# A change to a kernel

A Trainium2 kernel in raw Bass. Each change is traced through the code before it is run; then its result is given, and at the end why.

## The inputs

From the reference program:

~~~python
kernel_name = 'mk_prb_d4_jaxref_r8_629be7'
~~~

The reference program's inputs, by name, type and shape:

~~~text
L0_attn_x: float32 [4, 256, 512]
L0_attn_wq: float32 [512, 512]
L0_attn_wk: float32 [512, 512]
L0_attn_wv: float32 [512, 512]
L0_attn_wo: float32 [512, 512]
L0_ffn_gate_qweight: int32 [64, 1376]
L0_ffn_gate_scales: float32 [4, 1376]
L0_ffn_gate_qzeros: int32 [4, 172]
L0_ffn_gate_g_idx: int32 [512]
L0_ffn_up_qweight: int32 [64, 1376]
L0_ffn_up_scales: float32 [4, 1376]
L0_ffn_up_qzeros: int32 [4, 172]
L0_ffn_up_g_idx: int32 [512]
L0_ffn_down_qweight: int32 [172, 512]
L0_ffn_down_scales: float32 [10, 512]
L0_ffn_down_qzeros: int32 [10, 64]
L0_ffn_down_g_idx: int32 [1376]
L1_attn_w_qkv: float32 [768, 512]
L1_attn_b_qkv: float32 [768]
L1_attn_w_o: float32 [512, 512]
L1_attn_b_o: float32 [512]
L1_ffn_W_gate: float32 [1376, 512]
L1_ffn_W_up: float32 [1376, 512]
L1_ffn_W_down: float32 [512, 1376]
L2_attn_Wq: float32 [512, 4096]
L2_attn_bq: float32 [4096]
L2_attn_Wk: float32 [512, 4096]
L2_attn_bk: float32 [4096]
L2_attn_Wv: float32 [512, 4096]
L2_attn_bv: float32 [4096]
L2_attn_Wo: float32 [4096, 512]
L2_attn_bo: float32 [512]
L2_attn_gq: float32 [4096]
L2_attn_gk: float32 [4096]
L2_ffn_w1: float32 [1376, 512]
L2_ffn_w3: float32 [1376, 512]
L2_ffn_w2: float32 [512, 1376]
L2_ffn_lora_A1: float32 [16, 512]
L2_ffn_lora_B1: float32 [1376, 16]
L2_ffn_lora_A3: float32 [16, 512]
L2_ffn_lora_B3: float32 [1376, 16]
L2_ffn_lora_A2: float32 [16, 1376]
L2_ffn_lora_B2: float32 [512, 16]
L3_attn_wq_w: float32 [512, 512]
L3_attn_wq_b: float32 [512]
L3_attn_wk_w: float32 [16, 512]
L3_attn_wk_b: float32 [16]
L3_attn_wv_w: float32 [16, 512]
L3_attn_wv_b: float32 [16]
L3_attn_wo_w: float32 [512, 512]
L3_attn_wo_b: float32 [512]
L3_ffn_w1: float32 [1792, 512]
L3_ffn_w1_scale: float32 [14, 4]
L3_ffn_w3: float32 [1792, 512]
L3_ffn_w3_scale: float32 [14, 4]
L3_ffn_w2: float32 [512, 1792]
L3_ffn_w2_scale: float32 [4, 14]
~~~

## The kernel

This version passes the check below. Parts that the changes do not touch are left out, as marked.

~~~python
from contextlib import ExitStack
import numpy as np
import concourse.bass as bass
from concourse import mybir
P = 128
BATCH, SEQ, D = 4, 256, 512
TOK = BATCH * SEQ
HALF = 512
NH = TOK // HALF
KT = D // P
SLOTS = 4
HEADS, HD = 32, 16
HPC = P // HD
QC = HEADS // HPC
VW = HD + 1
KV1 = 8
PACK = 8
# ... lines 18 to 24 left out
RANK = 16
# ... lines 26 to 61 left out
    half = ang[:, np.arange(P) % (HD // 2)].T
# ... lines 63 to 69 left out
class Signal:
    def __init__(self, sem):
        self.sem = sem
        self.count = 1
    def reserve(self, n):
        base = self.count
# ... lines 76 to 82 stand in the diff
        def sb(name, shape, dt=F32):
            return ctx.enter_context(nc.sbuf_tensor(name, shape, dt))
        signals = []
        def sig(name):
            signals.append(Signal(ctx.enter_context(nc.semaphore(name))))
            return signals[-1]
# ... lines 89 to 101 left out
        xT = sb("xT", [P, KT, TOK])
        xn_hi = sb("xn_hi", [P, KT, TOK], F32R)
        xn_lo = sb("xn_lo", [P, KT, TOK], F32R)
# ... lines 105 to 108 left out
        def arena(*tensors):
            with ExitStack() as own:
                made = [own.enter_context(nc.sbuf_tensor(n, s, *(dt or [F32]))) for n, s, *dt in tensors]
            assert nc.sbuf_base == arena_at
            return made
        F11, F14 = -(-F0 // P), F3 // P
        x_nat, = arena(("x_nat", [P, TOK // P, D]))
        cen, sq, inv = arena(("cen", [P, KT, TOK]), ("sq", [P, KT, TOK]), ("inv", [P, TOK]))
        ROWS_DOWN = slice(64, 64 + GROUPS_DOWN)
        h0_hi, h0_lo, sgf0, hot, hot_d, packed, zero, scale, deq = arena(
            ("h0_hi", [P, F11, TOK], F32R), ("h0_lo", [P, F11, TOK], F32R), ("sgf0", [P, 2, NH, HALF]),
            ("hot", [P, F0]), ("hot_d", [P, F0]), ("packed", [P, F0 // PACK], I32),
# ... lines 121 to 129 stand in the diff
            ("at_q", [P, QC, TOK]), ("at_k", [P, QC, TOK]), ("at_v", [P, QC, TOK]),
            ("at_val", [P, TOK // P, QC, HPC, VW]), ("at_km", [P, 2, HPC, SEQ]), ("at_qs", [P, QC, SEQ]),
            ("at_p", [P, 3, 512]), ("at_pt", [P, 2, 512]), ("at_on", [P, 2, 2, P]),
            ("at_lo", [P, QC, TOK], F32R), ("at_small", [P, 64]))
# ... lines 134 to 142 left out
            ("wo_nat", [P, KT, GRP2 * P]), ("wo_hi", [P, KT, GRP2 * P], F32R), ("wo_lo", [P, KT, GRP2 * P], F32R),
            ("small2", [P, 4, 8]))
        bank = [ctx.enter_context(nc.psum_tensor(f"bank{i}", [P, 512], F32)) for i in range(8)]
        turn_bank = [bank[0], bank[1]]
# ... lines 147 to 152 stand in the diff
        cols_in = sig("cols_in")
        adapters_in = sig("adapters_in")
        cleared = sig("cleared")
        loaded = [sig(f"loaded{j}") for j in range(SLOTS)]
# ... lines 157 to 169 left out
        out_read = sig("out_read")
        step_a = sig("step_a")
        step_b = sig("step_b")
        step_c = sig("step_c")
        step_d = sig("step_d")
        step_e = sig("step_e")
# ... lines 176 to 183 left out
        ot_ready = sig("ot_ready")
        ot_hi = sig("ot_hi")
        ot_lo = sig("ot_lo")
        km_made = sig("km_made")
# ... lines 188 to 193 stand in the diff
        sq_done = sig("sq_done")
        raw_done = [sig("raw_q_done"), sig("raw_k_done")]
        ssq_done = sig("ssq_done")
        qk_in = [sig(f"qk_in{j}") for j in range(2)]
# ... lines 198 to 208 left out
        def loop(eng, n, body):
            if n > 2:
                with eng.Fori(0, n) as it:
                    body(it)
# ... lines 213 to 222 stand in the diff
        def join(sp, stage):
            sp.wait_ge(phase, 4 * (STAGES.index(stage) + 1))
        def bcast(ap, n):
            return ap.unsqueeze(1).broadcast_to([ap.shape[0], n, ap.shape[1]])
        def tail_bcast(ap, n):
            return ap.unsqueeze(2).broadcast_to([ap.shape[0], ap.shape[1], n])
        def at(half):
            return slice(half * HALF, (half + 1) * HALF)
# ... lines 231 to 248 left out
        def sp_slot(sp, s, i):
            if isinstance(i, int) and i < SLOTS or s.mode == "direct":
                sp.wait_ge(lo.sem, s.lo0 + before(i, SLOTS))
            elif s.mode == "dequant":
                sp.wait_ge(centred.sem, s.cen0 + before(i, SLOTS))
            else:
                sp.wait_ge(turned.sem, s.turned0 + before(i, SLOTS))
        def pool_scale(pool, s, i, j, w, factors):
            pool.wait_ge(loaded[j].sem, loaded_count(s, i, j))
            v = nat[:, j, 0:w].rearrange("p (k c) -> p k c", c=P)
            nc.gpsimd.tensor_tensor(v, v, tail_bcast(factors, P), ALU.mult).then_inc(scaled.sem, 1)
        def pe_turn(pe, s, i, j, views):
# ... lines 261 to 265 left out
            for k, v in enumerate(views):
                rows, width = v.shape[0], v.free_size()
                mm = nc.tensor.transpose(turn_bank[j % 2][0:width, k * P:k * P + rows], v, ident[0:rows, 0:rows])
            mm.then_inc(turned.sem, 1)
        def pe_spread(pe, s, i, j, g, hots, first, kts, cols):
            pe.wait_ge(dequant.sem, s.deq0 + before(i, 2))
            for k, (kt, rows) in enumerate(kts):
                for b, table in ((turn_bank[j % 2], zero), (bank[6 + j % 2], scale)):
                    n = cols.stop - cols.start if isinstance(cols, slice) else P
                    mm = nc.tensor.matmul(b[0:rows, k * P:k * P + n], hots[g, first + kt * P:first + kt * P + rows],
                                          table[g, cols], start=True, stop=True)
            mm.then_inc(turned.sem, 1)
# ... lines 278 to 301 left out
        def act_hi(act, s, i, j, parts):
            if s.mode == "direct":
                act.wait_ge(loaded[j].sem, loaded_count(s, i, j))
                act.wait_ge(used.sem, s.used0 + before(i, SLOTS))
# ... lines 306 to 313 left out
        def dve_lo(dve, s, i, j, parts):
            dve.wait_ge(hi.sem, s.hi0 + i + 1)
            src = chunk_source(s, j)
# ... lines 317 to 326 stand in the diff
                                              start=first and k == 0 and x == 0,
                                              stop=last and more is None and k == len(rows) - 1 and x == 2)
                if more is not None:
                    mm = nc.tensor.matmul(to[half][:, :], *more(half), start=False, stop=True)
                if last and half == 0:
                    mm.then_inc(half0.sem, 1)
            mm.then_inc(used.sem, 1)
# ... lines 334 to 338 left out
        def xn(k, half):
# ... lines 340 to 343 left out
        def sp_start(sp):
            def get(into, dst, src):
                sp.dma_start(dst, src, allow_slow_non_contiguous=True).then_inc(into.sem, 16)
                into.count += 16
# ... lines 348 to 357 left out
        def sp_columns(sp):
            def get(dst, src):
                sp.dma_start(dst, src, allow_slow_non_contiguous=True).then_inc(cols_in.sem, 16)
                cols_in.count += 16
            b = t["L1_attn_b_qkv"]
            for kv in range(KV1):
                rows = slice(kv * HD, (kv + 1) * HD)
# ... lines 365 to 377 left out
            for n, name in enumerate(("w1", "w3")):
                get(wscale[:, n, :, :], t[f"L3_ffn_{name}_scale"].rearrange("(o n) k -> o n k", o=1)
                    .broadcast_to([P, F14, KT]))
            get(wscale2[:, :, :], t["L3_ffn_w2_scale"].rearrange("(o n) k -> o n k", o=1)
                .broadcast_to([P, KT, F14]))
# ... lines 383 to 398 stand in the diff
                ins = nc.vector.memset(x[:, :], 0.0)
            ins.then_inc(cleared.sem, 1)
            dve.wait_ge(cst_in.sem, cst_in.count)
# ... lines 402 to 416 stand in the diff
            return s
        def pe_end(pe, s):
            for n in range(TOK // P):
                if n >= 2:
                    pe.wait_ge(out_read.sem, s.out0 + n - 1)
                for k in range(KT):
                    mm = nc.tensor.transpose(turn_bank[n % 2][:, k * P:(k + 1) * P],
                                             xT[:, k, n * P:(n + 1) * P], ident)
                mm.then_inc(step_a.sem, 1)
        def dve_end(dve, s):
            for n in range(TOK // P):
                dve.wait_ge(step_a.sem, s.a0 + n + 1)
                nc.vector.tensor_copy(x_nat[:, n, :], turn_bank[n % 2][:, :]).then_inc(out_read.sem, 1)
        def sp_end(sp, s):
            for n in range(TOK // P):
                sp.wait_ge(out_read.sem, s.out0 + n + 1)
                sp.dma_start(out_rows[:, n, :], x_nat[:, n, :]).then_inc(io.sem, 16)
            sp.wait_ge(io.sem, io.count + 16 * (TOK // P))
        def plan_end():
            s = Stage()
            s.out0, s.a0 = out_read.reserve(TOK // P), step_a.reserve(TOK // P)
            return s
# ... lines 439 to 484 stand in the diff
            s.nf, s.width, s.gate, s.up, s.h, s.sg, s.hf = nf, width, gate, up, h, sgf[:, 0], sgf[:, 1]
            s.spread, s.adapters, s.scales = spread, adapters, scales
            s.half00 = half0.reserve(2 * nf)
            s.gate0, s.up0 = gate_read.reserve(2 * nf), up_read.reserve(2 * nf)
# ... lines 489 to 492 left out
        def up_rounds(eng, s, ahead, work, opening, lead=LEAD):
# ... lines 494 to 512 left out
        def sp_up(sp, s, opening=False):
            def load(i, j, ft):
# ... lines 515 to 524 left out
                else:
                    rows = up_cols(s, ft)
                    n = rows.stop - rows.start if isinstance(rows, slice) else P
                    sp.dma_start(nat[0:n, j, :], w[rows, :]).then_inc(loaded[j].sem, 16)
            up_rounds(sp, s, load, lambda i, j, ft: None, opening, LEAD_LOAD)
        def pe_up(pe, s, opening=False):
# ... lines 531 to 536 left out
            def work(i, j, ft):
                pe.wait_ge((gate_read, up_read)[j % 2].sem, (s.gate0, s.up0)[j % 2] + 2 * ft)
                more = None
                if s.adapters:
# ... lines 541 to 547 stand in the diff
                for half in range(NH):
                    if j % 2 == 0:
                        if half == 0:
                            act.wait_ge(half0.sem, s.half00 + i + 1)
                            act.wait_ge(up_read.sem, s.up0 + 2 * ft)
                        else:
                            act.wait_ge(used.sem, s.used0 + i + 1)
                        nc.scalar.activation(s.sg[:, half, :], acc[0][half][:, :], ACT.Silu).then_inc(gate_read.sem, 1)
                    else:
                        act.wait_ge(up_read.sem, s.up0 + 2 * ft + half + 1)
                        nc.scalar.activation(s.h[0][:, bass.ds(ft, 1), at(half)].rearrange("p o c -> p (o c)"),
                                             s.hf[:, half, :], ACT.Copy).then_inc(h_hi_done.sem, 1)
# ... lines 560 to 607 left out
        def sp_proj(sp, s, opening=False):
# ... lines 609 to 613 left out
        def pe_proj(pe, s, opening=False):
# ... lines 615 to 617 left out
                elif s.mode != "direct":
                    pe_turn(pe, s, i, j, c["views"](j))
            def work(i, j, c):
# ... lines 621 to 627 stand in the diff
                eng.wait_ge(half0.sem, s.half00 + tile + 1)
            else:
                eng.wait_ge(used.sem, s.used0 + i + 1)
        def act_proj(act, s, opening=False):
            def work(i, j, c):
                if s.engine != "act" or not c["last"]:
                    return
                for half in range(NH):
# ... lines 636 to 638 left out
                    nc.scalar.activation(dst, acc[c["tile"] % 2][half][0:n, :], ACT.Identity,
                                         bias=0.0 if b is None else b, scale=factor).then_inc(out_read.sem, 1)
            proj_order(s, lambda i, j, c: act_hi(act, s, i, j, c["parts"]), work, opening)
        def dve_proj(dve, s, opening=False):
# ... lines 643 to 646 left out
            def work(i, j, c):
                if s.engine != "dve" or not c["last"]:
                    return
                for half in range(NH):
# ... lines 651 to 657 left out
                    ins.then_inc(out_read.sem, 1)
# ... lines 659 to 663 left out
        def nat_views(n, rows=P, last=P):
# ... lines 665 to 675 left out
        def down_chunks(w, width, scales=None, more=None):
            found = []
            nf = -(-width // P)
            for m in range(-(-w.shape[0] // P)):
                for kts in split_kts(nf):
                    a, b = kts[0] * P, min((kts[-1] + 1) * P, width)
                    last = b - kts[-1] * P
                    n = len(kts)
                    r = min(P, w.shape[0] - m * P)
                    c = dict(loads=[(slot(slice(0, r), slice(0, b - a)), w[m * P:m * P + r, a:b])],
                             parts=whole(n, last), rows=[P] * (n - 1) + [last], views=nat_views(n, last=last),
                             first=a == 0, last=b == width, k0=kts[0], tile=m)
# ... lines 688 to 693 left out
        def packed_down_chunks(w, width):
# ... lines 695 to 697 left out
            for m in range(KT):
                for kts in split_kts(nf):
                    n = len(kts)
                    last = min(P, width - kts[-1] * P)
# ... lines 702 to 712 left out
                    found.append(dict(loads=loads, parts=whole(n, last), rows=[P] * (n - 1) + [last],
                                      kts=[(k, P if k < kts[-1] else last) for k in kts],
                                      cols=slice(m * P, (m + 1) * P), first=kts[0] == 0,
                                      last=kts[-1] == nf - 1, k0=kts[0], tile=m))
            return found
        def dve_tables(dve, s):
            def chain(ins):
                s.count += 1
                ins.then_inc(step_b.sem, 1)
                dve.wait_ge(step_b.sem, s.count)
# ... lines 723 to 752 left out
        def pe_prep(pe, s):
            for n, (x, c, half) in enumerate(s.tiles):
                if n >= 2:
                    pe.wait_ge(step_b.sem, s.b0 + n - 1)
                r = s.rope[2]
                nc.tensor.matmul(turn_bank[n % 2][:, :], cst[:, r:r + P], x[:, c, at(half)], start=True, stop=True)\
                  .then_inc(step_a.sem, 1)
            for n in range(2 * s.n_v):
                if n >= 2:
                    pe.wait_ge(v_copied.sem, s.vc0 + n - 1)
                for j in range(4):
                    tt = 4 * (n % 2) + j
                    mm = nc.tensor.transpose(bank[2 + n % 2][:, j * P:(j + 1) * P],
                                             at_v[:, n // 2, tt * P:(tt + 1) * P], ident)
                mm.then_inc(v_ready.sem, 1)
# ... lines 768 to 807 left out
        def pe_att(pe, s):
            def body(b):
# ... lines 810 to 824 left out
                def turns(n):
# ... lines 826 to 828 left out
                    for j in range(4):
                        mm = nc.tensor.transpose(bank[3 + n % 2][:, j * P:(j + 1) * P],
                                                 at_p[:, n % 3, j * P:(j + 1) * P], ident)
                    mm.then_inc(pt_ready.sem, 1)
                def values(n):
# ... lines 834 to 839 left out
                    for x in range(nh):
                        for kb in range(qt + 1):
                            j = x * (qt + 1) + kb
                            v = at_val[:, bass.ds(2 * b + kb, 1), c if s.n_v > 1 else 0, h + x, :]
                            mm = nc.tensor.matmul(o[:, qt, h + x, :], at_pt[:, n % 2, j * P:(j + 1) * P],
                                                  v.rearrange("p o d -> p (o d)"), start=kb == 0, stop=kb == qt)
                    mm.then_inc(pv_done.sem, 1)
                def turn_out(c):
                    pe.wait_ge(o_normed.sem, s.on + QC * b + c + 1)
                    pe.wait_ge(ot_lo.sem, s.tl + QC * b + c)
                    for qt in range(2):
                        mm = nc.tensor.transpose(bank[7][:, qt * P:(qt + 1) * P], at_on[:, c % 2, qt, :], ident)
# ... lines 852 to 865 left out
        def dve_att(dve, s):
            def body(b):
# ... lines 868 to 878 left out
                def norm(c):
# ... lines 880 to 947 left out
        def sp_qk2(sp, s, opening=False):
# ... lines 949 to 1096 left out
        def pe_att2(pe, s):
# ... lines 1098 to 1110 left out
            def values(g, n):
# ... lines 1112 to 1118 left out
                for k in (2 * part, 2 * part + 1):
                    for y, (a, w) in enumerate(((xn_hi, w_hi), (xn_lo, w_hi), (xn_hi, w_lo))):
                        mm = nc.tensor.matmul(bank[3][:, :], a[:, k, tt * P:(tt + 1) * P], w[:, k, :],
                                              start=k == 0 and y == 0, stop=k == KT - 1 and y == 2)
                mm.then_inc((v_half, v_ready)[part].sem, 1)
            def turns(g, n):
# ... lines 1125 to 1128 left out
                for kb in range(2):
                    for qt in range(2):
                        mm = nc.tensor.transpose(bank[2][:, kb * SEQ + qt * P:kb * SEQ + (qt + 1) * P],
                                                 p2[:, n % 4, qt, kb * P:(kb + 1) * P], ident)
                mm.then_inc(pt_ready.sem, 1)
            def project(g, n):
# ... lines 1135 to 1144 left out
                for k in (2 * part, 2 * part + 1):
                    for y, (w, o) in enumerate(((wo_hi, o2_hi), (wo_hi, o2_lo), (wo_lo, o2_hi))):
                        mm = nc.tensor.matmul(bank[6 + m % 2][:, :], w[:, m, k * P:(k + 1) * P], o[:, half, k, :],
# ... lines 1148 to 1150 left out
            def outputs(g, n):
# ... lines 1152 to 1158 left out
                for kb in range(2):
                    mm = nc.tensor.matmul(bank[4 + n % 2][:, 0:SEQ], val2[:, half, 2 * b + kb, x * HD2:(x + 1) * HD2],
# ... lines 1161 to 1240 left out
        def dve_att2(dve, s):
            def norm(g, n):
# ... lines 1243 to 1271 left out
            def split(hi_sem, count, hi_part, lo_part, src, lo_sem):
                dve.wait_ge(hi_sem, count)
                nc.vector.tensor_tensor(lo_part, src, hi_part.bitcast(F32), ALU.subtract).then_inc(lo_sem, 1)
# ... lines 1275 to 1305 left out
        def pool_att2(pool, s):
            def scale_qk(g, e):
                q = 8 * g + e
                pool.wait_ge(qk_in[e % 2].sem, s.qi[e % 2] + 64 * g + 16 * (e // 2 + 1))
                half, _, _ = place(2 * e)
                v = qk_raw[:, e % 2, :, :]
                nc.gpsimd.tensor_tensor(v, v, rms[:, :, at(half)], ALU.mult).then_inc(qk_scaled.sem, 1)
            def split_qk(g, e):
                pool.wait_ge(qk_hi_done.sem, s.qh + 8 * g + e + 1)
                nc.gpsimd.tensor_tensor(qk_lo[:, e % 2, :, :], qk_raw[:, e % 2, :, :], qk_hi[:, e % 2, :, :].bitcast(F32),
                                        ALU.subtract).then_inc(qk_lo_done.sem, 1)
# ... lines 1317 to 1323 left out
        def sp_adapters(sp):
            sp.wait_ge(cleared.sem, 3)
            for dst, name in ((b13[0:RANK, 0:F0], "B1"), (b13[32:32 + RANK, 0:F0], "B3"), (b2[:, :], "B2")):
                sp.dma_start(dst, t[f"L2_ffn_lora_{name}"].rearrange("o r -> r o"), allow_slow_non_contiguous=True)\
                  .then_inc(adapters_in.sem, 16)
                adapters_in.count += 16
        def pool_adapters(pool):
            nc.gpsimd.memset(b13[:, :], 0.0).then_inc(cleared.sem, 1)
# ... lines 1332 to 1387 left out
        norms = []
        norms.append(plan_norm())
        up0 = plan_up(F0, "dequant", PACK, t["L0_ffn_gate_qweight"], t["L0_ffn_up_qweight"], (h0_hi, h0_lo), sgf0)
        down0 = plan_proj(packed_down_chunks(t["L0_ffn_down_qweight"], F0), "dequant", KT, h_of((h0_hi, h0_lo)), "dve")
        in0 = plan_proj(qkv0(), "turn", 3 * QC, rhs_xn, "act")
        prep0 = plan_prep((C_COS0, C_SIN0, C_ROT0), QC, QC)
        att0 = plan_att(QC, QC)
        wo0 = plan_proj(wo(t["L0_attn_wo"]), "turn", KT, rhs_out, "dve")
        norms.append(plan_norm())
        up1 = plan_up(F0, "turn", 1, t["L1_ffn_W_gate"], t["L1_ffn_W_up"], (h1_hi, h1_lo), sgf1)
        down1 = plan_proj(down_chunks(t["L1_ffn_W_down"], F0), "turn", KT, h_of((h1_hi, h1_lo)), "dve")
        in1 = plan_proj(qkv1(), "turn", QC + 2, rhs_xn, "act")
        prep1 = plan_prep((C_COS1, C_SIN1, C_ROT1), 1, 1)
        att1 = plan_att(1, 1)
        wo1 = plan_proj(wo(t["L1_attn_w_o"], bias1, True), "turn", KT, rhs_out, "dve")
        norms.append(plan_norm())
        low_in = plan_proj(adapter_chunks(), "turn", 1, rhs_xn, "act")
        up2 = plan_up(F0, "turn", 1, t["L2_ffn_w1"], t["L2_ffn_w3"], (h2_hi, h2_lo), sgf2, adapters=True)
        low_down = plan_proj(adapters_down(), "turn", 1, h_of((h2_hi, h2_lo)), "act")
        down2 = plan_proj(down_chunks(t["L2_ffn_w2"], F0, more=lambda m: lambda half: (
            b2[:, m * P:(m + 1) * P], low[0:RANK, at(half)])), "turn", KT, h_of((h2_hi, h2_lo)), "dve")
        qk2 = plan_qk2()
        rms2 = plan_rms()
        att2 = plan_att2()
        norms.append(plan_norm())
        up3 = plan_up(F3, "scaled", 1, t["L3_ffn_w1"], t["L3_ffn_w3"], (h3_hi, h3_lo), sgf3, scales=wscale)
        down3 = plan_proj(down_chunks(t["L3_ffn_w2"], F3, scales=wscale2), "scaled", KT, h_of((h3_hi, h3_lo)), "dve")
        in3 = plan_proj(qkv3(), "turn", QC + 2, rhs_xn, "act")
        prep3 = plan_prep(None, 1, 1)
# ... lines 1417 to 1425 stand in the diff
            sp_up(sp, up0)
            sp_proj(sp, down0, True)
            sp_proj(sp, down0)
            sp_proj(sp, in0, True)
            sp_proj(sp, in0)
            sp_proj(sp, wo0, True)
# ... lines 1432 to 1437 stand in the diff
            sp_proj(sp, in1)
# ... lines 1439 to 1446 stand in the diff
            sp_proj(sp, low_down, True)
            sp_proj(sp, low_down)
            sp_proj(sp, down2, True)
            sp_proj(sp, down2)
# ... lines 1451 to 1459 left out
            sp_proj(sp, in3)
            sp_proj(sp, wo3, True)
            sp_proj(sp, wo3)
# ... lines 1463 to 1472 stand in the diff
            barrier(pe, "up0")
            pe_proj(pe, down0)
            pe_proj(pe, in0, True)
            barrier(pe, "down0")
# ... lines 1477 to 1479 left out
            barrier(pe, "prep0")
            pe_att(pe, att0)
            pe_proj(pe, wo0, True)
            barrier(pe, "att0")
            pe_proj(pe, wo0)
# ... lines 1485 to 1491 stand in the diff
            pe_proj(pe, down1)
            pe_proj(pe, in1, True)
            barrier(pe, "down1")
# ... lines 1495 to 1497 left out
            barrier(pe, "prep1")
            pe_att(pe, att1)
            pe_proj(pe, wo1, True)
            barrier(pe, "att1")
            pe_proj(pe, wo1)
# ... lines 1503 to 1509 stand in the diff
            pe_up(pe, up2)
            pe_proj(pe, low_down, True)
            barrier(pe, "up2")
            pe_proj(pe, low_down)
            pe_proj(pe, down2, True)
            barrier(pe, "low_down")
            pe_proj(pe, down2)
            pe_qk2(pe, qk2, True)
            barrier(pe, "down2")
            pe_qk2(pe, qk2)
            barrier(pe, "qk2")
            pe_rms(pe, rms2)
            barrier(pe, "rms2")
            pe_att2(pe, att2)
# ... lines 1524 to 1530 stand in the diff
            pe_proj(pe, down3)
            pe_proj(pe, in3, True)
            barrier(pe, "down3")
# ... lines 1534 to 1536 left out
            barrier(pe, "prep3")
            pe_att(pe, att3)
            pe_proj(pe, wo3, True)
            barrier(pe, "att3")
            pe_proj(pe, wo3)
            barrier(pe, "wo3")
            pe_end(pe, end)
# ... lines 1544 to 1553 stand in the diff
            barrier(act, "up0")
            act_proj(act, down0)
            act_proj(act, in0, True)
            barrier(act, "down0")
            act_proj(act, in0)
            barrier(act, "in0")
            barrier(act, "prep0")
            act_att(act, att0)
            act_proj(act, wo0, True)
            barrier(act, "att0")
            act_proj(act, wo0)
            act.wait_ge(cols_in.sem, cols_in.count)
# ... lines 1566 to 1572 stand in the diff
            act_proj(act, down1)
            act_proj(act, in1, True)
            barrier(act, "down1")
            act_proj(act, in1)
            barrier(act, "in1")
            barrier(act, "prep1")
            act_att(act, att1)
            act_proj(act, wo1, True)
            barrier(act, "att1")
            act_proj(act, wo1)
# ... lines 1583 to 1589 stand in the diff
            act_up(act, up2)
            act_proj(act, low_down, True)
            barrier(act, "up2")
            act_proj(act, low_down)
            act_proj(act, down2, True)
            barrier(act, "low_down")
            act_proj(act, down2)
            act_qk2(act, qk2, True)
            barrier(act, "down2")
            act_qk2(act, qk2)
            barrier(act, "qk2")
            act_rms(act, rms2)
            barrier(act, "rms2")
            act_att2(act, att2)
# ... lines 1604 to 1610 stand in the diff
            act_proj(act, down3)
            act_proj(act, in3, True)
            barrier(act, "down3")
            act_proj(act, in3)
            barrier(act, "in3")
            barrier(act, "prep3")
            act_att(act, att3)
            act_proj(act, wo3, True)
            barrier(act, "att3")
            act_proj(act, wo3)
            barrier(act, "wo3")
# ... lines 1622 to 1631 stand in the diff
            barrier(dve, "up0")
            dve_proj(dve, down0)
            dve_proj(dve, in0, True)
            barrier(dve, "down0")
# ... lines 1636 to 1638 left out
            barrier(dve, "prep0")
            dve_att(dve, att0)
            dve_proj(dve, wo0, True)
            barrier(dve, "att0")
            dve_proj(dve, wo0)
# ... lines 1644 to 1650 stand in the diff
            dve_proj(dve, down1)
            dve_proj(dve, in1, True)
            barrier(dve, "down1")
# ... lines 1654 to 1656 left out
            barrier(dve, "prep1")
            dve_att(dve, att1)
            dve_proj(dve, wo1, True)
            barrier(dve, "att1")
            dve_proj(dve, wo1)
# ... lines 1662 to 1668 stand in the diff
            barrier(dve, "low_in")
            dve_up(dve, up2)
            dve_proj(dve, low_down, True)
            barrier(dve, "up2")
            dve_proj(dve, low_down)
            dve_proj(dve, down2, True)
            barrier(dve, "low_down")
            dve_proj(dve, down2)
            dve_qk2(dve, qk2, True)
            barrier(dve, "down2")
            dve_qk2(dve, qk2)
            barrier(dve, "qk2")
            dve_rms(dve, rms2)
            barrier(dve, "rms2")
            dve_att2(dve, att2)
# ... lines 1684 to 1690 stand in the diff
            dve_proj(dve, down3)
            dve_proj(dve, in3, True)
            barrier(dve, "down3")
# ... lines 1694 to 1696 left out
            barrier(dve, "prep3")
            dve_att(dve, att3)
            dve_proj(dve, wo3, True)
            barrier(dve, "att3")
            dve_proj(dve, wo3)
            barrier(dve, "wo3")
            dve_end(dve, end)
            barrier(dve, "end")
        @block.gpsimd
# ... lines 1706 to 1714 stand in the diff
            pool_proj(pool, down0)
            barrier(pool, "down0")
            pool_proj(pool, in0)
            barrier(pool, "in0")
            pool_prep(pool, prep0)
            barrier(pool, "prep0")
            pool_att(pool, att0)
            barrier(pool, "att0")
# ... lines 1723 to 1729 stand in the diff
            barrier(pool, "down1")
            pool_proj(pool, in1)
            barrier(pool, "in1")
            pool_prep(pool, prep1)
            barrier(pool, "prep1")
            pool_att(pool, att1)
            barrier(pool, "att1")
# ... lines 1737 to 1744 stand in the diff
            barrier(pool, "up2")
            pool_proj(pool, low_down)
            barrier(pool, "low_down")
            pool_proj(pool, down2)
            barrier(pool, "down2")
            pool_qk2(pool, qk2)
            barrier(pool, "qk2")
            barrier(pool, "rms2")
            pool_att2(pool, att2)
# ... lines 1754 to 1760 stand in the diff
            pool_proj(pool, down3)
            barrier(pool, "down3")
            pool_proj(pool, in3)
            barrier(pool, "in3")
            pool_prep(pool, prep3)
            barrier(pool, "prep3")
            pool_att(pool, att3)
            barrier(pool, "att3")
            pool_proj(pool, wo3)
            barrier(pool, "wo3")
            barrier(pool, "end")
# ... lines 1772 to 1783 left out
~~~

## The check

Each version is built for the chip and then run in the instruction-level simulator with its race detector on. The run must end, and the outputs must be finite and agree with the reference within bounds. A version can fail by a data race, a semaphore race, a deadlock, NaN or inf, wrong values, a read of memory that it has not written, or a refusal by the build. The simulator fills memory that was never written with NaN and refuses most reads of bytes that still belong to an earlier tile.

## Change 1, to the kernel above

~~~diff
--- before.py
+++ after.py
@@ -76,7 +76,7 @@
         self.count += n
         return base
 class Stage:
-    pass
+    norm = None
 def build(nc, t, out):
     ctx = ExitStack()
     with ctx:
@@ -121,9 +121,9 @@
             ("zero", [P, F0]), ("scale", [P, F0]), ("deq", [P, 2, D]))
         h1_hi, h1_lo, sgf1 = arena(
             ("h1_hi", [P, F11, TOK], F32R), ("h1_lo", [P, F11, TOK], F32R), ("sgf1", [P, 2, NH, HALF]))
-        h2_hi, h2_lo, sgf2, b13, b13s, low, b2 = arena(
+        h2_hi, h2_lo, sgf2, b13s, low, _, b13, b2 = arena(
             ("h2_hi", [P, F11, TOK], F32R), ("h2_lo", [P, F11, TOK], F32R), ("sgf2", [P, 2, NH, HALF]),
-            ("b13", [48, F11 * P]), ("b13s", [48, SLOTS, P]), ("low", [48, TOK]), ("b2", [RANK, D]))
+            ("b13s", [48, SLOTS, P]), ("low", [48, TOK]), ("pad2", [P, 3 * TOK]), ("b13", [48, F11 * P]), ("b2", [RANK, D]))
         h3_hi, h3_lo, sgf3 = arena(
             ("h3_hi", [P, F14, TOK], F32R), ("h3_lo", [P, F14, TOK], F32R), ("sgf3", [P, 2, NH, HALF]))
         at_q, at_k, at_v, at_val, at_km, at_qs, at_p, at_pt, at_on, at_lo, at_small = arena(
@@ -147,6 +147,7 @@
         acc = [[bank[2], bank[3]], [bank[4], bank[5]]]
         qk_dram = nc.dram_tensor("qk_scratch", (H2, 2, P, TOK), F32).ap()
         phase = ctx.enter_context(nc.semaphore("phase"))
+        begun = ctx.enter_context(nc.semaphore("begun"))
         x_in = sig("x_in")
         cst_in = sig("cst_in")
         tables_in = sig("tables_in")
@@ -188,6 +189,7 @@
         qs_made = sig("qs_made")
         stored = [sig(f"stored{j}") for j in range(SLOTS)]
         norm_done = sig("norm_done")
+        xn_done = [sig("xn0_done"), sig("xn1_done")]
         v_ready = sig("v_ready")
         v_copied = sig("v_copied")
         small = sig("small")
@@ -213,10 +215,10 @@
             else:
                 for it in range(n):
                     body(it)
-        STAGES = ["start", "norm0", "up0", "down0", "in0", "prep0", "att0", "wo0",
-                  "norm1", "up1", "down1", "in1", "prep1", "att1", "wo1",
-                  "norm2", "low_in", "up2", "low_down", "down2", "qk2", "rms2", "att2",
-                  "norm3", "up3", "down3", "in3", "prep3", "att3", "wo3", "end"]
+        STAGES = ["start", "up0", "down0", "in0", "prep0", "att0", "wo0",
+                  "up1", "down1", "in1", "prep1", "att1", "wo1",
+                  "low_in", "up2", "low_down", "down2", "qk2", "rms2", "att2",
+                  "up3", "down3", "in3", "prep3", "att3", "wo3", "end"]
         def barrier(eng, stage):
             eng.drain().then_inc(phase, 1)
             eng.wait_ge(phase, 4 * (STAGES.index(stage) + 1))
@@ -317,10 +319,12 @@
             for r, c in parts:
                 ins = nc.vector.tensor_tensor(w_lo[r, j, c], src[r, c], w_hi[r, j, c].bitcast(F32), ALU.subtract)
             ins.then_inc(lo.sem, 1)
-        def pe_chunk(pe, s, i, j, rows, rhs, to, first=True, last=True, more=None):
+        def pe_chunk(pe, s, i, j, rows, rhs, to, first=True, last=True, more=None, norm=None):
             pe.wait_ge(lo.sem, s.lo0 + i + 1)
             for half in range(NH):
                 for k, n in enumerate(rows):
+                    if norm is not None:
+                        pe.wait_ge(xn_done[half].sem, norm.xn0[half] + k + 1)
                     r_hi, r_lo = rhs(k, half)
                     for x, (w, r) in enumerate(((w_hi, r_hi), (w_hi, r_lo), (w_lo, r_hi))):
                         mm = nc.tensor.matmul(to[half][:, :], w[0:n, j, k * P:(k + 1) * P], r,
@@ -383,16 +387,16 @@
         def pe_start(pe, s):
             pe.wait_ge(cst_in.sem, cst_in.count)
             pe.wait_ge(x_in.sem, x_in.count)
-            for k in range(KT):
-                for half in range(NH):
-                    n = NH * k + half
+            for half in range(NH):
+                for k in range(KT):
+                    n = KT * half + k
                     if n >= 2:
                         pe.wait_ge(out_read.sem, s.out0 + n - 1)
                     for j in range(4):
                         mm = nc.tensor.transpose(turn_bank[n % 2][:, j * P:(j + 1) * P],
                                                  x_nat[:, 4 * half + j, k * P:(k + 1) * P], ident)
                     mm.then_inc(step_a.sem, 1)
-        def dve_start(dve, s):
+        def dve_start(dve):
             nc.vector.memset(eps[:, 0:1], LN_EPS)
             nc.vector.memset(eps[:, 1:2], RMS_EPS)
             for x in (hot, zero, scale):
@@ -402,15 +406,15 @@
             dve.wait_ge(tables_in.sem, tables_in.count)
             dve_tables(dve, tables_up)
             dve_tables(dve, tables_down)
-            for k in range(KT):
-                for half in range(NH):
-                    n = NH * k + half
-                    dve.wait_ge(step_a.sem, s.a0 + n + 1)
-                    nc.vector.tensor_copy(xT[:, k, at(half)], turn_bank[n % 2][:, :]).then_inc(out_read.sem, 1)
-        def act_start(act):
+        def act_start(act, s):
             act.wait_ge(cst_in.sem, cst_in.count)
             nc.scalar.activation(ident16[:, :], ident, ACT.Copy)
             nc.scalar.activation(mask16[:, :], cst[:, C_MASK:C_MASK + P], ACT.Copy)
+            for half in range(NH):
+                for k in range(KT):
+                    n = KT * half + k
+                    act.wait_ge(step_a.sem, s.a0 + n + 1)
+                    nc.scalar.activation(xT[:, k, at(half)], turn_bank[n % 2][:, :], ACT.Copy).then_inc(out_read.sem, 1)
         def plan_start():
             s = Stage()
             s.out0, s.a0 = out_read.reserve(KT * NH), step_a.reserve(KT * NH)
@@ -439,46 +443,54 @@
         def plan_norm():
             s = Stage()
             s.a0, s.b0, s.c0, s.d0, s.e0 = (x.reserve(n) for x, n in (
-                (step_a, 4), (step_b, 2), (step_c, 4), (step_d, 4), (step_e, 2)))
+                (step_a, 2 * NH), (step_b, NH * KT), (step_c, NH * (KT + 1)), (step_d, NH * (KT + 1)), (step_e, NH * KT)))
+            s.xn0 = [x.reserve(KT) for x in xn_done]
             return s
+        TILES = [(half, k) for half in range(NH) for k in range(KT)]
         def pe_norm(pe, s):
             mean = cst[:, C_MEAN:C_MEAN + P]
             for half in range(NH):
                 for k in range(KT):
                     mm = nc.tensor.matmul(acc[0][half][:, :], mean, xT[:, k, at(half)], start=k == 0, stop=k == KT - 1)
                 mm.then_inc(step_a.sem, 1)
+            for n, (half, k) in enumerate(TILES):
+                pe.wait_ge(step_c.sem, s.c0 + n + 1)
+                mm = nc.tensor.matmul(acc[1][half][:, :], mean, sq[:, k, at(half)], start=k == 0, stop=k == KT - 1)
+                if k == KT - 1:
+                    mm.then_inc(step_a.sem, 1)
+        def dve_norm(dve, s):
+            for half, k in TILES:
+                dve.wait_ge(step_a.sem, s.a0 + half + 1)
+                nc.vector.tensor_tensor(cen[:, k, at(half)], xT[:, k, at(half)], acc[0][half][:, :], ALU.subtract)\
+                  .then_inc(step_b.sem, 1)
             for half in range(NH):
-                pe.wait_ge(step_c.sem, s.c0 + half + 1)
+                dve.wait_ge(step_c.sem, s.c0 + NH * KT + half + 1)
+                nc.vector.reciprocal(inv[:, at(half)], inv[:, at(half)]).then_inc(step_d.sem, 1)
+                dve.wait_ge(step_d.sem, s.d0 + (KT + 1) * half + 1)
                 for k in range(KT):
-                    mm = nc.tensor.matmul(acc[1][half][:, :], mean, sq[:, k, at(half)], start=k == 0, stop=k == KT - 1)
-                mm.then_inc(step_a.sem, 1)
-        def dve_norm(dve, s):
+                    nc.vector.tensor_tensor(cen[:, k, at(half)], cen[:, k, at(half)], inv[:, at(half)], ALU.mult)\
+                      .then_inc(step_d.sem, 1)
+                if half == 0:
+                    low_norm(dve, s, half)
+        def low_norm(eng, s, half):
+            for k in range(KT):
+                eng.wait_ge(step_e.sem, s.e0 + KT * half + k + 1)
+                (nc.vector, nc.gpsimd)[half].tensor_tensor(xn_lo[:, k, at(half)], cen[:, k, at(half)],
+                                                           xn_hi[:, k, at(half)].bitcast(F32), ALU.subtract)\
+                    .then_inc(xn_done[half].sem, 1)
+        def act_norm(act, s):
+            for n, (half, k) in enumerate(TILES):
+                act.wait_ge(step_b.sem, s.b0 + n + 1)
+                nc.scalar.activation(sq[:, k, at(half)], cen[:, k, at(half)], ACT.Square).then_inc(step_c.sem, 1)
             for half in range(NH):
-                dve.wait_ge(step_a.sem, s.a0 + half + 1)
-                nc.vector.tensor_tensor(cen[:, :, at(half)], xT[:, :, at(half)], bcast(acc[0][half][:, :], KT),
-                                        ALU.subtract).then_inc(step_b.sem, 1)
-            for half in range(NH):
-                dve.wait_ge(step_c.sem, s.c0 + 2 + half + 1)
-                nc.vector.reciprocal(inv[:, at(half)], inv[:, at(half)]).then_inc(step_d.sem, 1)
-                dve.wait_ge(step_d.sem, s.d0 + 2 * half + 1)
-                nc.vector.tensor_tensor(cen[:, :, at(half)], cen[:, :, at(half)], bcast(inv[:, at(half)], KT),
-                                        ALU.mult).then_inc(step_d.sem, 1)
-        def act_norm(act, s):
-            for half in range(NH):
-                act.wait_ge(step_b.sem, s.b0 + half + 1)
-                nc.scalar.activation(sq[:, :, at(half)], cen[:, :, at(half)], ACT.Square).then_inc(step_c.sem, 1)
-            for half in range(NH):
-                act.wait_ge(step_a.sem, s.a0 + 2 + half + 1)
+                act.wait_ge(step_a.sem, s.a0 + NH + half + 1)
                 nc.scalar.activation(inv[:, at(half)], acc[1][half][:, :], ACT.Sqrt, bias=eps[:, 0:1])\
                   .then_inc(step_c.sem, 1)
-            for half in range(NH):
-                act.wait_ge(step_d.sem, s.d0 + 2 * half + 2)
-                nc.scalar.activation(xn_hi[:, :, at(half)], cen[:, :, at(half)], ACT.Copy).then_inc(step_e.sem, 1)
+            for half, k in TILES:
+                act.wait_ge(step_d.sem, s.d0 + (KT + 1) * half + k + 2)
+                nc.scalar.activation(xn_hi[:, k, at(half)], cen[:, k, at(half)], ACT.Copy).then_inc(step_e.sem, 1)
         def pool_norm(pool, s):
-            for half in range(NH):
-                pool.wait_ge(step_e.sem, s.e0 + half + 1)
-                nc.gpsimd.tensor_tensor(xn_lo[:, :, at(half)], cen[:, :, at(half)], xn_hi[:, :, at(half)].bitcast(F32),
-                                        ALU.subtract)
+            low_norm(pool, s, 1)
         def plan_up(width, mode, dmas, gate, up, h, sgf, spread=None, adapters=False, scales=None):
             nf = -(-width // P)
             s = plan_chunks(2 * nf, mode, dmas)
@@ -541,7 +553,7 @@
                     pe.wait_ge(small.sem, s.small0 + i + 1)
                     r = slice(32 * (j % 2), 32 * (j % 2) + RANK)
                     more = lambda half: (b13s[r, j, :], low[r, at(half)])
-                pe_chunk(pe, s, i, j, [P] * KT, xn, acc[j % 2], more=more)
+                pe_chunk(pe, s, i, j, [P] * KT, xn, acc[j % 2], more=more, norm=s.norm if j == 0 else None)
             up_rounds(pe, s, ahead, work, opening)
         def act_up(act, s, opening=False):
             def work(i, j, ft):
@@ -621,7 +633,7 @@
                 if c["first"] and c["tile"] >= 2:
                     pe.wait_ge(out_read.sem, s.out0 + 2 * (c["tile"] - 1))
                 pe_chunk(pe, s, i, j, c["rows"], lambda k, half: s.rhs(c["k0"] + k, half, c["rows"][k]),
-                         acc[c["tile"] % 2], c["first"], c["last"], c.get("more"))
+                         acc[c["tile"] % 2], c["first"], c["last"], c.get("more"), s.norm if i == 0 else None)
             proj_order(s, ahead, work, opening)
         def sums_ready(eng, s, i, tile, half):
             if half == 0:
@@ -1417,9 +1429,12 @@
         att3 = plan_att(1, 1)
         wo3 = plan_proj(wo(t["L3_attn_wo_w"], bias3), "turn", KT, rhs_out, "dve")
         end = plan_end()
+        for n, first in enumerate((up0, up1, low_in, up3)):
+            first.norm = norms[n]
         block = ctx.enter_context(nc.Block())
         @block.sync
         def _(sp):
+            sp.wait_ge(begun, 1)
             sp_start(sp)
             sp_up(sp, up0, True)
             sp_columns(sp)
@@ -1432,6 +1447,7 @@
             sp_proj(sp, wo0)
             sp_up(sp, up1, True)
             sp_up(sp, up1)
+            sp_adapters(sp)
             sp_proj(sp, down1, True)
             sp_proj(sp, down1)
             sp_proj(sp, in1, True)
@@ -1439,8 +1455,6 @@
             sp_proj(sp, wo1, True)
             sp_proj(sp, wo1)
             sp_proj(sp, low_in, True)
-            join(sp, "wo1")
-            sp_adapters(sp)
             sp_proj(sp, low_in)
             sp_up(sp, up2, True)
             sp_up(sp, up2)
@@ -1463,10 +1477,10 @@
             sp_end(sp, end)
         @block.tensor
         def _(pe):
+            pe.wait_ge(begun, 1)
             pe_start(pe, start)
             barrier(pe, "start")
             pe_norm(pe, norms[0])
-            barrier(pe, "norm0")
             pe_up(pe, up0, True)
             pe_up(pe, up0)
             pe_proj(pe, down0, True)
@@ -1485,7 +1499,6 @@
             pe_up(pe, up1, True)
             barrier(pe, "wo0")
             pe_norm(pe, norms[1])
-            barrier(pe, "norm1")
             pe_up(pe, up1)
             pe_proj(pe, down1, True)
             barrier(pe, "up1")
@@ -1503,7 +1516,6 @@
             pe_proj(pe, low_in, True)
             barrier(pe, "wo1")
             pe_norm(pe, norms[2])
-            barrier(pe, "norm2")
             pe_proj(pe, low_in)
             pe_up(pe, up2, True)
             barrier(pe, "low_in")
@@ -1524,7 +1536,6 @@
             pe_up(pe, up3, True)
             barrier(pe, "att2")
             pe_norm(pe, norms[3])
-            barrier(pe, "norm3")
             pe_up(pe, up3)
             pe_proj(pe, down3, True)
             barrier(pe, "up3")
@@ -1544,10 +1555,10 @@
             barrier(pe, "end")
         @block.scalar
         def _(act):
-            act_start(act)
+            act.wait_ge(begun, 1)
+            act_start(act, start)
             barrier(act, "start")
             act_norm(act, norms[0])
-            barrier(act, "norm0")
             act_up(act, up0, True)
             act_up(act, up0)
             act_proj(act, down0, True)
@@ -1566,7 +1577,6 @@
             act_up(act, up1, True)
             barrier(act, "wo0")
             act_norm(act, norms[1])
-            barrier(act, "norm1")
             act_up(act, up1)
             act_proj(act, down1, True)
             barrier(act, "up1")
@@ -1583,7 +1593,6 @@
             act_proj(act, low_in, True)
             barrier(act, "wo1")
             act_norm(act, norms[2])
-            barrier(act, "norm2")
             act_proj(act, low_in)
             act_up(act, up2, True)
             barrier(act, "low_in")
@@ -1604,7 +1613,6 @@
             act_up(act, up3, True)
             barrier(act, "att2")
             act_norm(act, norms[3])
-            barrier(act, "norm3")
             act_up(act, up3)
             act_proj(act, down3, True)
             barrier(act, "up3")
@@ -1622,10 +1630,10 @@
             barrier(act, "end")
         @block.vector
         def _(dve):
-            dve_start(dve, start)
+            dve.wait_ge(begun, 1)
+            dve_start(dve)
             barrier(dve, "start")
             dve_norm(dve, norms[0])
-            barrier(dve, "norm0")
             dve_up(dve, up0, True)
             dve_up(dve, up0)
             dve_proj(dve, down0, True)
@@ -1644,7 +1652,6 @@
             dve_up(dve, up1, True)
             barrier(dve, "wo0")
             dve_norm(dve, norms[1])
-            barrier(dve, "norm1")
             dve_up(dve, up1)
             dve_proj(dve, down1, True)
             barrier(dve, "up1")
@@ -1662,7 +1669,6 @@
             dve_proj(dve, low_in, True)
             barrier(dve, "wo1")
             dve_norm(dve, norms[2])
-            barrier(dve, "norm2")
             dve_proj(dve, low_in)
             dve.wait_ge(adapters_in.sem, adapters_in.count)
             dve_up(dve, up2, True)
@@ -1684,7 +1690,6 @@
             dve_up(dve, up3, True)
             barrier(dve, "att2")
             dve_norm(dve, norms[3])
-            barrier(dve, "norm3")
             dve_up(dve, up3)
             dve_proj(dve, down3, True)
             barrier(dve, "up3")
@@ -1706,9 +1711,9 @@
         def _(pool):
             for x in signals:
                 pool.sem_inc(x.sem, 1)
+            pool.sem_inc(begun, 1)
             barrier(pool, "start")
             pool_norm(pool, norms[0])
-            barrier(pool, "norm0")
             pool_up(pool, up0, True)
             pool_up(pool, up0)
             barrier(pool, "up0")
@@ -1723,7 +1728,7 @@
             pool_proj(pool, wo0)
             barrier(pool, "wo0")
             pool_norm(pool, norms[1])
-            barrier(pool, "norm1")
+            pool_adapters(pool)
             pool_up(pool, up1)
             barrier(pool, "up1")
             pool_proj(pool, down1)
@@ -1737,8 +1742,6 @@
             pool_proj(pool, wo1)
             barrier(pool, "wo1")
             pool_norm(pool, norms[2])
-            pool_adapters(pool)
-            barrier(pool, "norm2")
             pool_proj(pool, low_in)
             barrier(pool, "low_in")
             pool_up(pool, up2)
@@ -1754,7 +1757,6 @@
             pool_up(pool, up3, True)
             barrier(pool, "att2")
             pool_norm(pool, norms[3])
-            barrier(pool, "norm3")
             pool_up(pool, up3)
             pool_proj(pool, down3, True)
             barrier(pool, "up3")
~~~

### Trace

1. The hunks, in order.
- `Stage.norm = None`: a class default.
- Arena h2: reordered to `b13s, low, pad2, b13, b2`, with a 12 KiB pad.
- New semaphores `begun` and `xn_done[0..1]`; `STAGES` loses norm0..norm3.
- `pe_chunk` gets `norm` and waits on `xn_done[half]`.
- `pe_start` becomes half-major; the xT copy moves from DVE to ACT (banks 0 and 1, `step_a`, `out_read`).
- The norm is tiled by (half, k): `cen`, `sq`, `inv`, `xn_hi`, `xn_lo`, banks 2 to 5, `step_a..e`. DVE makes `xn_lo` half 0 and Pool half 1.
- `pe_up` and `pe_proj` pass `s.norm`; `first.norm` is assigned after planning.
- `sp_adapters` moves to after up1's loads, `pool_adapters` to after norm 1; `join(sp, "wo1")` goes.
- All norm barriers go; every other engine waits on `begun`.

2. `begun`. Pool runs `pool.sem_inc(x.sem, 1)` for each signal, then `pool.sem_inc(begun, 1)`. PE, ACT, DVE and SP each open with `wait_ge(begun, 1)`. Every signal therefore holds 1, matching `self.count = 1`, before another engine or a DMA touches it. Pool waits for no other engine before that increment, so no cycle arises.

3. Barrier counts. `barrier` waits for `4 * (index + 1)`. Are all four norm barriers removed on all four engines? PE, ACT, DVE and Pool each lose norm0, norm1, norm2 and norm3: 16 calls against four names. Up0 now has index 1 and needs phase 8, which the start barrier (4) plus four drains gives. Any `join` in omitted lines cannot be seen; names other than the norms still resolve.

4. Start. PE and ACT both use n = 4*half + k. For n = 0 and 1 PE does not wait. For n = 2 it waits for `out0 + 1`, ACT's copy of tile 0, before reusing bank 0; for n = 7, `out0 + 6`, the copy of tile 5, which used bank 1. ACT waits for `a0 + n + 1`. ACT may read PSUM and write SBUF. `act_start` now receives `s`, and its call passes `start`; `dve_start` drops it at the call too. The start barrier drains ACT before the norm reads xT, and orders PE's x_nat reads before the overlapping `cen` writes. Closed.

5. Norm counts, with bases at 0.
- `step_a`: two mean groups give 1 and 2, two variance groups 3 and 4. ACT waits for 2+half+1, that is 3 and 4; reserved 4.
- `step_b`: eight subtractions; ACT tile n waits for n+1.
- `step_c`: eight squares, then two square roots, total 10; PE waits for 1..8, DVE for 9 and 10.
- `step_d`: half 0 reciprocal gives 1, multiplies 2..5; half 1 reciprocal 6, multiplies 7..10. DVE waits for 1 and 6; ACT waits for 2..5 and 7..10.
- `step_e`: ACT gives 1..8; DVE takes 1..4 and Pool 5..8.
- `xn_done`: four on each, matching `reserve(KT)`.
No count is off.

6. Can DVE's inserted `low_norm(dve, s, 0)` before half 1 form a cycle? It needs `step_e` 1..4, which needs `step_d` 2..5, already issued by DVE, and ACT past both square roots. Those need `step_a` 4, hence eight squares and eight subtractions, all issued by DVE in its first loop. Half 1's reciprocal comes after, with `step_c` 10 already produced. No cycle.

7. In-engine hazards. The Trainium skill warns that consecutive DVE instructions are not safe read-after-write without a semaphore. The multiply reads `cen` written by DVE's first loop: DVE waited for `step_c` 9, ACT reached that only after all eight `step_b` waits. The multiply of `inv` waits for `step_d` on the reciprocal. `low_norm` reads `cen` after `step_e`, whose ACT producer waited for that multiply. The in-place multiply over `cen` against ACT's square reads is closed by `step_c` 9, which needs all eight squares. ACT's square root reads bank 4 or 5 only after that bank's variance group.

8. Does PE overwrite banks 2 to 5 early, without the barrier? Chunk 0 writes `acc[0][0]` after `xn_done[0]` reaches 1. That rests on ACT's `xn_hi`, after ACT has observed all eight subtractions, so DVE's reads of banks 2 and 3 are complete. Chunk 1 writes banks 4 and 5 after chunk 0 waited for `xn_done[1]` 4; that rests on half 1's reciprocal, which waited for `step_c` 10, both square roots. No collision.

9. Are xn reads covered? Chunk 0 loops k = 0..3 in each half and waits for `norm.xn0[half] + k + 1` before its three matmuls. `xn_done` follows both the `xn_lo` write and, through `step_e`, the `xn_hi` write. Later chunks follow in PE order, so slots 1 to 3 need no wait. In a loop, `j == 0` repeats waits that are already met. `low_in` waits at i = 0, and up2 inherits its order. `first.norm` names up0, up1, low_in and up3, the first consumers of each norm. Stages without it see None.

10. Arena overlap in the norm. `cen` is 16 KiB, `sq` 16, `inv` 4: 36 KiB. `h_hi` begins at the same `arena_at`, so ACT's write of `h[0][ft]` may hit `cen` while Pool still reads it? The first such write waits for `up_read` of chunk 1 half 0, which needs chunk 1's matmuls, after chunk 0's wait for `xn_done[1]` 4. Pool's final read of `cen` is then complete, as are the DVE and ACT reads. The silu target `sgf` lies beyond both h tensors. Closed by `pe.wait_ge(xn_done[half].sem, ...)`.

11. Earlier adapters. F0's definition is left out; the name F11 suggests 11. Then h and sgf take 104 KiB, `b13s` 2, `low` 4, pad 12, so `b13` starts at 122 KiB. The at arena is 48+17+16+4+6+4+2+16+0.25 = 113.25 KiB, and h1 with sgf1 ends at 104. `b13` therefore survives up1, att1 and norm 2. Without the pad it would start at 110 and be hit by attention. `b2` ends at 129.5 KiB; F14 = 14 makes h3 128 KiB, and h0's arena holds h0 and sgf0 (104), four F0-wide fp32 rows, packed and deq, near 130 KiB. No larger demand is evident.

12. Order of those writes. Pool clears `b13` after the wo0 barrier, past layer 0's tables in the same bytes. SP waits for `cleared` 3: 1 from the initial increment, one from `dve_start`, one from Pool, as printed. The `b2` DMA stands behind the same wait. DVE waits for `adapters_in.count` before up2, and SP's block is traced first, so the count is full. PE reads `b2` in down2, after barrier up2. Pool's clear depends only on norm 1, which needs nothing from SP past up1; no cycle. Whether qk2's opening touches `b2`'s new place is in lines left out.

13. Engine legality. DVE and Pool do fp32 subtracts on SBUF only; DVE's `cen` subtraction has one PSUM input. Pool never names a bank. `xn_lo` by DVE is an F32R output of the same kind as `w_lo` in `dve_lo`.

14. Nothing found fails. The riskiest access is ACT's `h_hi` write over `cen` without a norm barrier; the `xn_done` wait in `pe_chunk` closes it through chunk 0. The residue is the omitted arena and qk2 lines. The forecast is a pass.

Verdict before the run: it passes the check (chance of passing: 83 in 100).

### Result

The version passed the check.

## Why change 1 passed

A near version failed with a semaphore race:

~~~text
SemaphoreRace: Activation (I-9661) waits for semaphore $125 step_a >= 2, which can be met by Pool (I-15353) (incremented it to 1), PE (I-1207) (incremented it to 2) and also by PE (I-1207) (incremented it to 2), PE (I-1211) (incremented it to 3): on hardware the wait may pass after either.
~~~

From that version to this one:

~~~diff
--- before.py
+++ after.py
@@ -148,4 +148,5 @@
         qk_dram = nc.dram_tensor("qk_scratch", (H2, 2, P, TOK), F32).ap()
         phase = ctx.enter_context(nc.semaphore("phase"))
+        begun = ctx.enter_context(nc.semaphore("begun"))
         x_in = sig("x_in")
         cst_in = sig("cst_in")
@@ -1434,4 +1435,5 @@
         @block.sync
         def _(sp):
+            sp.wait_ge(begun, 1)
             sp_start(sp)
             sp_up(sp, up0, True)
@@ -1476,4 +1478,5 @@
         @block.tensor
         def _(pe):
+            pe.wait_ge(begun, 1)
             pe_start(pe, start)
             barrier(pe, "start")
@@ -1553,4 +1556,5 @@
         @block.scalar
         def _(act):
+            act.wait_ge(begun, 1)
             act_start(act, start)
             barrier(act, "start")
@@ -1627,4 +1631,5 @@
         @block.vector
         def _(dve):
+            dve.wait_ge(begun, 1)
             dve_start(dve)
             barrier(dve, "start")
@@ -1707,4 +1712,5 @@
             for x in signals:
                 pool.sem_inc(x.sem, 1)
+            pool.sem_inc(begun, 1)
             barrier(pool, "start")
             pool_norm(pool, norms[0])
~~~

The place most easily broken is the start. Pool raises every signal by 1 (`for x in signals: pool.sem_inc(x.sem, 1)`), and ACT now waits on `step_a` in `act_start` for tiles PE produces, before any barrier. The line that keeps it right is `pool.sem_inc(begun, 1)` after that loop, with `wait_ge(begun, 1)` opening PE, ACT, DVE and SP.

The near version lacks exactly those lines. Its message names ACT's wait for `step_a >= 2`, met by Pool's increment to 1 plus PE (I-1207) to 2, or by PE's I-1207 to 2 and I-1211 to 3. The wait is likely the one for tile 0, `s.a0 + n + 1` = 2. Nothing ordered Pool's increment before that wait, so the value 2 could stand for one tile or two. With `begun`, Pool's increments precede PE's and ACT's first instruction. The rule, that a wait must not be reachable through different unordered increments, comes from the message.

Before the change DVE did these copies after `dve_tables`, whose `chain` waits on `step_b`. Pool raises `step_b` after `step_a`, so those waits likely ordered Pool's `step_a` increment ahead of DVE's `step_a` waits. ACT's wait on `cst_in` does not do that, because Pool raises `cst_in` before `step_a`.

The norm's removed barriers are held by `pe.wait_ge(xn_done[half].sem, norm.xn0[half] + k + 1)`, as half 0's and half 1's counts recount to four each.

On a chip. No chip run of this version is shown, and a pass in the simulator leaves that open.

The trace in hindsight. The forecast was right. Step 2 decided it: Pool's increments precede every other engine's first touch, the very order whose absence failed the near version; steps 5 to 10 close the norm. The recounts of `step_a` to `step_e` and of the banks hold. Step 11 is false in its byte counts: `sgf` is `[P, 2, NH, HALF]`, 8 KiB and not 16, so with F11 = 11 h and sgf take 96 KiB and not 104. `b13` then starts at 114 KiB (102 without the pad), `b2` ends at 121.5, h3 with sgf3 takes 120 for F14 = 14, and h0's arena comes to near 122. Its conclusion stands, but `b13` clears the attention arena's 113.25 KiB by only 0.75 KiB.

Step 11 rested on left-out lines: F0's value and the arena's start; it took F11 = 11 from the name and a similar guess for F14, so even the corrected byte offsets are conditional. Step 12 left qk2's opening open. The result settles that no checker fault comes from the adapters' move or from qk2 over `b2`; it does not confirm the offsets themselves.

To carry over. When a semaphore is preset by one engine's increment and a change gives another engine an early wait on it, check that the preset is ordered before that wait, as `begun` does here, or that each increment the wait does not count is ordered after the wait or after the increments it counts.
